# A change to a kernel

A Trainium2 kernel in raw Bass. Each change is traced through the code before it is run; then its result is given, and at the end why.

## The inputs

The reference program's inputs, by name, type and shape:

~~~text
x: float32 [4, 512, 256]
ctx_768: float32 [4, 512, 192]
L0_xattn_Wq: float32 [256, 1024]
L0_xattn_Wk: float32 [192, 1024]
L0_xattn_Wv: float32 [192, 1024]
L0_xattn_Wo: float32 [1024, 256]
L0_xattn_bo: float32 [256]
L0_xattn_q_down: float32 [256, 32]
L0_xattn_q_up: float32 [32, 1024]
L0_xattn_q_alpha: float32 [1]
L0_xattn_k_down: float32 [192, 32]
L0_xattn_k_up: float32 [32, 1024]
L0_xattn_k_alpha: float32 [1]
L0_xattn_v_down: float32 [192, 32]
L0_xattn_v_up: float32 [32, 1024]
L0_xattn_v_alpha: float32 [1]
L0_xattn_o_down: float32 [1024, 32]
L0_xattn_o_up: float32 [32, 256]
L0_xattn_o_alpha: float32 [1]
L0_xattn_Wk_ipa: float32 [192, 1024]
L0_xattn_Wv_ipa: float32 [192, 1024]
L0_ffn_wg1: float32 [256, 64]
L0_ffn_bg1: float32 [64]
L0_ffn_wg2: float32 [64, 8]
L0_ffn_w_in: float32 [8, 256, 512]
L0_ffn_w_out: float32 [8, 512, 256]
L1_xattn_Wq: float32 [256, 512]
L1_xattn_Wk: float32 [192, 512]
L1_xattn_Wv: float32 [192, 512]
L1_xattn_Wout: float32 [512, 256]
L1_xattn_bout: float32 [256]
L1_ffn_w_gate: float32 [1024, 256]
L1_ffn_w_up: float32 [1024, 256]
L1_ffn_w_down: float32 [256, 1024]
~~~

## The kernel

This version passes the check below. Parts that the changes do not touch are left out, as marked.

~~~python
from contextlib import ExitStack
import concourse.bass as bass
from concourse import mybir
F32 = mybir.dt.float32
FR = mybir.dt.float32r
BF16 = mybir.dt.bfloat16
F16 = mybir.dt.float16
I32 = mybir.dt.int32
U32 = mybir.dt.uint32
ALU = mybir.AluOpType
ACT = mybir.ActivationFunctionType
AX = mybir.AxisListType
P = 128
BANK = 512
B, N, D = 4, 512, 256
C = 192
CR = C // 2
QT = N // P
TILES = B * QT
KC = D // P
DH = 64
RANK = 32
EPS = 1e-5
# ... lines 24 to 29 left out
    def __init__(self, sem, per=1, by=None):
        self.sem, self.per, self.by = sem, per, by
# ... lines 32 to 37 left out
class Turn:
    def __init__(self, sem, base):
        self.sem, self.base = sem, base
def turn_of(stats, group, nc, name, total):
    made = stats["turns"].setdefault(group, {})
    if name not in made:
        made[name] = [stats["scope"].enter_context(nc.semaphore(f"{group}_{name}")), 0]
    turn = Turn(made[name][0], made[name][1])
    made[name][1] += total
    return turn
class Chain:
    def __init__(self, eng, sem, start=0):
        self.eng, self.sem, self.n = eng, sem, start
    def link(self, ins, by=0):
        self.n += 1
        ins.then_inc(self.sem, 1)
        self.eng.wait_ge(self.sem, self.n)
def bcast(ap, n):
    p, a = ap.shape
    return ap.rearrange("p (a o) -> p a o", o=1).broadcast_to([p, a, n])
def pool_copy(pool, out, in_, one):
    p, m, n = in_.shape
    return pool.tensor_tensor(out, in_, one[0:p, :].rearrange("p (a o) -> p a o", o=1).broadcast_to([p, m, n]), ALU.mult)
class ExpertWeights:
    E, H, PARTS, EARLY = 8, 512, 16, 10
    def __init__(self, nc, tag, stats, w):
        self.nc, self.tag, self.stats, self.w = nc, tag, stats, w
        self.room = ExitStack()
    def place(self):
        def sem(name):
            return self.stats["scope"].enter_context(self.nc.semaphore(f"{self.tag}_{name}"))
        E, H = self.E, self.H
        W = self.room.enter_context(self.nc.sbuf_tensor(f"{self.tag}_W", [P, E, 4, KC * H], F16))
        self.kinds = [W[:, :, n, :] if n % 2 == 0 else W[:, :, n, :].bitcast(BF16) for n in range(4)]
        self.WIN = [w.rearrange("p e (c n) -> p e c n", n=H) for w in self.kinds[0:2]]
        self.WOUT = [w.rearrange("p e (c n) -> p e c n", n=D) for w in self.kinds[2:4]]
        self.loaded = [sem(f"w_loaded{k}") for k in range(2)]
        self.rest_loaded = [sem(f"w_rest_loaded{k}") for k in range(2)]
        self.hi, self.split, self.split_v = sem("w_hi"), sem("w_split"), sem("w_split_v")
    def part(self, k):
        if k < self.EARLY:
            return k % 2, k // 2
        n = self.PARTS - self.EARLY
        return (k - self.EARLY) // (n // 2), self.EARLY // 2 + (k - self.EARLY) % (n // 2)
    def source(self, which, e):
        return self.w[("w_in", "w_out")[which]][e]
    def load(self, sp, k):
        which, e = self.part(k)
        if k >= 2:
            sp.wait_ge(self.split, 2 * (k - 1))
        src = self.source(which, e)
        sp.dma_start(self.raw[:, k % 2, :].rearrange("p (c n) -> p c n", n=src.shape[2]), src).then_inc(self.loaded[k % 2], 16)
    def half(self, j):
# ... lines 91 to 102 stand in the diff
        n = (self.PARTS - self.EARLY) // 2
        src = self.w[("w_in", "w_out")[which]][self.EARLY // 2:self.E]
        sp.dma_start(rest[:, which * n:(which + 1) * n, :].rearrange("p e (c n) -> p e c n", n=src.shape[3]),
                     src.rearrange("e p c n -> p e c n")).then_inc(self.rest_loaded[which], 16)
    def high(self, a, k, rest):
        which, e = self.part(k)
        a.wait_ge(self.rest_loaded[which], 16)
        a.activation(self.kinds[2 * which][:, e, :], rest[:, k - self.EARLY, :], ACT.Copy).then_inc(self.hi, 1)
    def low(self, v, k, rest):
        which, e = self.part(k)
        v.wait_ge(self.hi, 2 * self.EARLY + k - self.EARLY + 1)
        v.tensor_tensor(self.kinds[2 * which + 1][:, e, :], rest[:, k - self.EARLY, :], self.kinds[2 * which][:, e, :],
# ... lines 115 to 123 stand in the diff
    def place(self):
        def sb(name, shape, dt):
            return self.room.enter_context(self.nc.sbuf_tensor(f"{self.tag}_{name}", shape, dt, side="right"))
# ... lines 127 to 133 stand in the diff
            return self.stats["scope"].enter_context(self.nc.semaphore(f"{self.tag}_{name}"))
        self.loaded = [turn_of(self.stats, "attn", self.nc, f"w_{n}_loaded", 16) for n in "qkv"]
        self.sums_ready, self.scale, self.rounded, self.ready = (sem(f"w_{n}") for n in ("sums_ready", "scale", "rounded", "ready"))
        self.chain = sem("w_chain")
# ... lines 138 to 160 stand in the diff
    def round(self, a):
        a.wait_ge(self.scale, 1)
        for k in range(3):
            a.activation(self.raw[k][:, :], self.raw[k][:, :], ACT.Copy, bias=self.MAGIC,
                         scale=self.wr[:, k:k + 1]).then_inc(self.rounded, 1)
    def bound(self, v, k):
        v.wait_ge(self.rounded, k + 1)
        self.ch.link(v.tensor_scalar(self.raw[k][:, :], self.raw[k][:, :], self.MAGIC + 1.0, self.MAGIC - 1.0, ALU.min, ALU.max))
    def write(self, v, k):
        v.tensor_scalar(self.W[k][:, :], self.raw[k][:, :], self.MAGIC, None, ALU.subtract).then_inc(self.ready, 1)
def attention(nc, tag, X, ident, identh, stats, w, ctx_t, heads, ipa, scratch, x_in=None, routed=None, nxt=None, ffn=None):
    HD = heads * DH
    PAIRS = heads // 2
    OC = HD // P
    HALVES = HD // BANK
    U = PAIRS * QT
    G = B * U
    KEYS = N - IPA if ipa else N
    HIPA = heads * IPA
    RING, PRING, PTS, SLOTS, VBANKS = 3, 8, 4, 2, 4
# ... lines 181 to 189 stand in the diff
        at.setdefault(step, []).append((kind, b, k))
    for b in range(B):
        s0 = b * U
        for c in range(1, PAIRS):
            plan(s0 + 4 * c - 4, "q", b, c)
            plan(s0 + 4 * c - 2, "k", b, c)
        if ipa:
            for kt, u in enumerate((5, 7, 17, 19)):
                plan(s0 + u, "v", b, 2 * kt + 1)
            if b + 1 < B:
                for kt, u in enumerate((21, 23, 33, 35)):
                    plan(s0 + u, "v", b + 1, 2 * kt)
            plan(s0 + U + 3, "i", b, 0)
        if b + 1 < B:
            plan(s0 + U - 7, "x", b + 1, 0)
            plan(s0 + U - 5, "x", b + 1, 1)
            plan(s0 + U - 4, "q", b + 1, 0)
            plan(s0 + U - 2, "k", b + 1, 0)
        for half in range(HALVES):
            t0 = s0 + 16 * half + 22
            for qt in range(QT):
                plan(t0 + 2 * qt, "o", b, half * QT + qt)
                plan(t0 + 2 * qt + 3, "y", b, half * QT + qt)
    v_jobs = [("v", 0, 2 * kt) for kt in range(QT)] if ipa else [("v", b, kt) for b in range(B - 1) for kt in range(QT)]
    first = [("x", 0, 0), ("x", 0, 1), ("q", 0, 0), ("k", 0, 0)]
# ... lines 215 to 221 stand in the diff
    NV = len(v_jobs) + len(first)
    outs = [u for u in jobs if u[0] == "o"]
    OUT = {u: n for n, u in enumerate(outs)}
    ctx = ExitStack()
    first_out = ExitStack() if nxt else ctx
    with ctx:
        def sb(name, shape, dt, within=ctx):
            return within.enter_context(nc.sbuf_tensor(f"{tag}_{name}", shape, dt, side="right" if nxt and within is ctx else "left"))
        def sem(name, total):
            return turn_of(stats, "attn", nc, name, total)
        def ipa_sem(name):
            return sem(name, 0) if ipa else None
        def wait(eng, s, n):
            eng.wait_ge(s.sem, s.base + n)
        ps = ctx.enter_context(nc.psum_tensor(f"{tag}_ps", [P, 8, BANK], F32))
        S_BANK, O_BANK, PJ_BANK = 0, 4, 6
        PARTS = (("h", F16), ("l", BF16))
# ... lines 239 to 252 left out
        PT = [sb(f"PT{k}", [P, 2, 2 * QT, P], F16) for k in range(PTS)]
# ... lines 254 to 272 left out
        if nxt:
            first_out.close()
            nxt.place()
            nxt.raw = sb("wraw", [P, 2, nxt.E * P], F32)
        words = PHL[:, :, :, :].rearrange("p r s n -> p (r s n)").bitcast(F32)
        raw = [words[:, s * 2048:s * 2048 + 2 * HD] for s in range(2)]
# ... lines 279 to 297 left out
        w_loaded = [sem(f"w_{n}_loaded", 32 if ipa and n == "o" else 16) for n in WNAMES]
# ... lines 299 to 308 left out
        up_loaded = [ipa_sem(f"up_{n}_loaded") for n in WNAMES]
# ... lines 310 to 328 left out
        pt_loaded = [sem(f"pt_loaded{k}", 16 * TURNS * G // PTS) for k in range(PTS)]
# ... lines 330 to 333 left out
        pj_free = sem("pj_free", len(jobs))
        s_filled = sem("s_filled", G)
        max_ready = sem("max_ready", G)
        p_ready = sem("p_ready", 2 * G)
        pl_ready = sem("pl_ready", 2 * G)
        pv_done = sem("pv_done", G)
        o_rz = sem("o_rz", G // 2)
        o_ready = sem("o_ready", G // 2)
# ... lines 342 to 349 left out
        if ffn:
            ffn.signals()
        ln_links = ctx.enter_context(nc.semaphore(f"{tag}_ln_links"))
        def bank_of(u):
            n = JOB[u]
# ... lines 355 to 357 left out
        def _(sp):
            def weight(name):
                k = WNAMES.index(name)
                if k >= 2 and not (ipa and name == "o"):
                    wait(sp, w_split, k - 1)
                if ipa and name == "o":
                    wait(sp, up_split, 2)
                    for i in range(2):
                        sp.dma_start(late[i].rearrange("p (c n) -> p c n", n=D), w[name][:, 4 * i:4 * i + 4, :]).then_inc(w_loaded[k].sem, 16)
                    return
                sp.dma_start(raw[k % 2].rearrange("p (c n) -> p c n", n=w[name].shape[2]), w[name]).then_inc(w_loaded[k].sem, 16)
            def load_craw(b):
                if b == 1:
                    wait(sp, pj_filled, JOB["x", 0, 1] + 1)
# ... lines 372 to 383 left out
            def load_up(name):
                k = WNAMES.index(name)
                sp.dma_start(up_raw[name], w["up"][name]).then_inc(up_loaded[k].sem, 16)
            if ipa:
# ... lines 388 to 400 left out
                sp.dma_start(X[:, 0:QT, :], x_in[:, 0:QT, :]).then_inc(x_loaded.sem, 16)
                weight("k")
                weight("o")
                sp.dma_start(X[:, QT:TILES, :], x_in[:, QT:TILES, :]).then_inc(x_rest.sem, 16)
# ... lines 405 to 408 left out
                sp.dma_start(scratch["vwo"], VWOT.rearrange("p (c n) -> p c n", n=D)).then_inc(vwo_stored.sem, 16)
                wait(sp, vwo_stored, 16)
                load_vwo(0)
            else:
                weight("v")
# ... lines 414 to 419 stand in the diff
                weight("q")
                load_ct(2)
                load_ct(3)
                weight("o")
                sp.dma_start(bias[:, :], w["bias"]).then_inc(bias_loaded.sem, 16)
                wait(sp, mixed, 2)
                load_parts(1)
            for n in range(G):
                b, u = n // U, n % U
# ... lines 429 to 436 left out
                    sp.dma_start_transpose(out=PT[n % PTS][:, h:h + each, :, :].rearrange("p h k n -> p (h k) n"),
                                           in_=PHL[:, e:e + each, :, :].rearrange("p r s n -> p (r s n)")).then_inc(pt_loaded[n % PTS].sem, 16)
                if ipa and u == 29 and b + 2 < B:
                    wait(sp, pj_filled, JOB["x", b + 1, 1] + 1)
                    wait(sp, ct_stored[b], 16)
# ... lines 442 to 449 stand in the diff
                if ipa and u == 18 and b:
                    wait(sp, pj_filled, JOB["y", b - 1, 2 * QT - 1] + 1)
                    load_vwo(b)
                if n in LOAD_AT:
                    nxt.load(sp, LOAD_AT[n])
        @block.gpsimd
        def _(pool):
# ... lines 457 to 459 left out
            def lower(name):
                k = WNAMES.index(name)
                hi, lo = split_of[name]
                wait(pool, w_hi, k + 1)
                if ipa and name == "o":
                    for i in range(2):
                        c = slice(4 * i, 4 * i + 4)
                        last = pool.tensor_tensor(lo[:, c, :].rearrange("p c n -> p (c n)"), late[i],
                                                  hi[:, c, :].rearrange("p c n -> p (c n)"), ALU.subtract)
                    last.then_inc(w_split.sem, 1)
                    return
                pool.tensor_tensor(lo[:, :, :].rearrange("p c n -> p (c n)"), raw[k % 2],
                                   hi[:, :, :].rearrange("p c n -> p (c n)"), ALU.subtract).then_inc(w_split.sem, 1)
# ... lines 473 to 489 left out
            for n in range(G):
                b, u = n // U, n % U
# ... lines 492 to 498 left out
                if u == 8:
                    wait(pool, bias_loaded, 16)
                    wait(pool, xn_ready, b + 1)
                    xb = X[:, b * QT:(b + 1) * QT, :]
# ... lines 503 to 509 stand in the diff
            def lora(name):
                k = WNAMES.index(name)
                wait(pe, down_split, 1 if k == 0 else 2)
                wait(pe, up_split, k + 1)
# ... lines 514 to 516 left out
                for j in range(4):
# ... lines 518 to 522 left out
                    else:
                        kc, half = j // 2, j % 2
                        last = mm(ps[:, j, :], DS[:, d0 + kc * P:d0 + (kc + 1) * P], US[name][:, half * BANK:(half + 1) * BANK],
                                  start=True, stop=True)
                last.then_inc(lora_ready.sem, 1)
            def bank(u):
                n = JOB[u]
                ahead = VBANKS if n < NV else 2
                if n >= ahead:
                    wait(pe, pj_free, n - ahead + 1)
# ... lines 533 to 538 left out
            def project_v(b, k):
                kt, half = k // HALVES, k % HALVES
# ... lines 541 to 543 left out
                five(bank(("v", b, k)), lambda o, x, kc, s, a, z: mm(
                    o, t[:, x, kt * P:(kt + 1) * P], WV[s][:, kc, half * BANK:(half + 1) * BANK],
# ... lines 546 to 552 left out
            def project_q(b, c):
                if c == 0:
                    wait(pe, pj_free, JOB["x", b, 1] + 1)
# ... lines 556 to 576 left out
            def turn_out(b, k):
                half, qt = k // QT, k % QT
                wait(pe, o_ready, (b * U + 16 * (half + 1)) // 2)
                o = bank(("o", b, k))
                for c in range(4):
                    last = pe.transpose(o[:, c * P:(c + 1) * P], O[:, (b * HALVES + half) % 2, qt, c * P:(c + 1) * P], ident[:, :])
                last.then_inc(pj_filled.sem, 1)
            def project_y(b, k):
                half, qt = k // QT, k % QT
                wait(pe, pj_free, JOB["o", b, k] + 1)
                image = ipa and half == HALVES - 1
# ... lines 588 to 590 left out
                for c in range(4):
                    for n, (i, j) in enumerate(((0, 0), (0, 1), (1, 0))):
                        last = mm(o, OT[i][:, qt % 2, c, :], WO[j][:, 4 * half + c, :], start=(c == 0 and n == 0),
# ... lines 594 to 597 left out
            RUN = {"v": project_v, "x": turn_x, "q": project_q, "k": project_k, "o": turn_out, "y": project_y,
                   "i": lambda b, k: turn_image(b),
                   "s": lambda b, k: ffn.sums(pe, bank(("s", b, k))).then_inc(pj_filled.sem, 1)}
            def scores(n):
                c, qt = n // QT, n % QT
                if qt == 0:
                    wait(pe, pj_free, JOB["k", n // U, c % PAIRS] + 1)
# ... lines 605 to 612 left out
            def weigh(n):
# ... lines 614 to 617 left out
                if ipa and n % 16 == 0:
                    wait(pe, pj_free, JOB["v", b, 2 * (QT - 1) + n // 16 % 2] + 1)
                vh, vl = VH[b % len(VH)], VL[b % len(VH)]
                for h in range(2):
                    m = (2 * (n % 2) + h) * (DH + 1)
                    o = ps[:, O_BANK + n // 2 % 2, m:m + DH + 1]
                    for kt in range(QT):
                        r = slice(0, P - (N - KEYS) if kt == QT - 1 else P)
                        hi, lo = PT[n % PTS][r, h, kt, :], PT[n % PTS][r, h, QT + kt, :]
# ... lines 627 to 691 left out
        def _(a):
            def copy(out, in_, scale=1.0):
                return a.activation(out, in_, ACT.Copy, scale=scale)
            def w_high(name):
                k = WNAMES.index(name)
                if ipa:
                    wait(a, w_ready, k + 1)
                else:
                    wait(a, w_loaded[k], 16)
                hi = split_of[name][0]
                if ipa and name == "o":
                    for i in range(2):
                        last = copy(hi[:, 4 * i:4 * i + 4, :].rearrange("p c n -> p (c n)"), late[i])
                    last.then_inc(w_hi.sem, 1)
                    return
                copy(hi[:, :, :].rearrange("p c n -> p (c n)"), raw[k % 2]).then_inc(w_hi.sem, 1)
# ... lines 708 to 710 left out
            def up_high(name):
                k = WNAMES.index(name)
                wait(a, up_loaded[k], 16)
                copy(US[name], up_raw[name]).then_inc(up_hi.sem, 1)
            def filled(u):
                wait(a, pj_filled, JOB[u] + 1)
                return ps[:, bank_of(u), :]
            def high(u):
                kind, b, k = u
                if kind == "v":
                    kt, half = k // HALVES, k % HALVES
                    if ipa and b:
                        wait(a, pv_done, (b - 1) * U + 16 * half + 16)
                    m = BANK // DH
                    copy(VH[b % len(VH)][:, kt, half * m:(half + 1) * m, 0:DH],
# ... lines 726 to 734 left out
                if kind == "o":
                    n = OUT[u]
                    if n >= 2:
                        kind2, b2, k2 = outs[n - 2]
                        wait(a, pj_filled, JOB["y", b2, k2] + 1)
# ... lines 740 to 775 left out
                high(first[3])
                wait(a, vwo_filled, 1)
                copy(VWOT, ps[0:B * 2 * IPA, 2:6, :].rearrange("p a n -> p (a n)")).then_inc(vwo_copied.sem, 1)
            else:
                w_high("v")
# ... lines 781 to 786 stand in the diff
                for u in v_jobs[6:]:
                    high(u)
                high(first[0])
                high(first[1])
                w_high("o")
                for u in first[2:]:
                    high(u)
            for g in range(G + TAIL):
                if 1 <= g <= G:
# ... lines 796 to 799 left out
                if ipa and g % U == 1 and g > U:
                    b = g // U - 1
                    wait(a, ipa_sub, b + 1)
                    a.activation(SI2[:, b % 2, 0:QT * heads, :], SI2[:, b % 2, 0:QT * heads, :], ACT.Exp).then_inc(ipa_exp.sem, 1)
                if ipa and g % U == 4 and g // U + 1 < B:
# ... lines 805 to 812 stand in the diff
                wait(v, pj_hi, HI[u] + 1)
                return ps[:, bank_of(u), :]
            def merge(name):
                k = WNAMES.index(name)
                wait(v, w_loaded[k], 32 if name == "o" else 16)
# ... lines 818 to 824 left out
                v.scalar_tensor_tensor(out=raw[k % 2], in0=ps[:, 0:4, :].rearrange("p a n -> p (a n)"),
                                       scalar=alr[:, MERGE[name]:MERGE[name] + 1], in1=raw[k % 2], op0=ALU.mult,
                                       op1=ALU.add).then_inc(w_ready.sem, 1)
            def up_low(name):
                k = WNAMES.index(name)
                wait(v, up_hi, k + 1)
                r = slice(RANK, 2 * RANK)
                v.tensor_tensor(US[name][r, :], up_raw[name][r, :], US[name][r, :].bitcast(F32), ALU.subtract).then_inc(up_split.sem, 1)
            def down_low(k, cols):
                wait(v, down_hi, k + 1)
                r = slice(2 * RANK, 3 * RANK)
                v.tensor_tensor(DS[r, cols], down_raw[r, cols], DS[r, cols].bitcast(F32), ALU.subtract).then_inc(down_split.sem, 1)
            def lower(name):
                k = WNAMES.index(name)
                hi, lo = split_of[name]
                wait(v, w_hi, k + 1)
                v.tensor_tensor(lo[:, :, :].rearrange("p c n -> p (c n)"), raw[k % 2],
                                hi[:, :, :].rearrange("p c n -> p (c n)"), ALU.subtract).then_inc(w_split.sem, 1)
            def normalise_x(b):
                if ipa and b:
                    wait(v, ct_split, 2 * b + 2)
                for t in range(QT):
                    n = b * QT + t
                    last = v.tensor_scalar(xn[:, t, :], X[:, n, :], stats["mv"][:, n, 0:1], stats["rstd"][:, n:n + 1],
                                           ALU.subtract, ALU.mult)
                last.then_inc(xn_ready.sem, 1)
            def low(u):
                kind, b, k = u
                if kind == "v":
                    kt, half = k // HALVES, k % HALVES
                    m = BANK // DH
                    i = b % len(VH)
                    v.tensor_tensor(VL[i][:, kt, half * m:(half + 1) * m, :], hi_done(u).rearrange("p (h d) -> p h d", d=DH),
                                    VH[i][:, kt, half * m:(half + 1) * m, 0:DH], ALU.subtract).then_inc(pj_free.sem, 1)
                if kind == "x":
                    v.tensor_tensor(XT[1][:, k, :], hi_done(u), XT[0][:, k, :], ALU.subtract).then_inc(pj_free.sem, 1)
                if kind in "qk":
                    c = b * PAIRS + k
                    T, scale = (Q, SCALE) if kind == "q" else (K, 1.0)
                    v.scalar_tensor_tensor(out=T[:, c % SLOTS, 1, :], in0=hi_done(u), scalar=scale,
                                           in1=T[:, c % SLOTS, 0, :], op0=ALU.mult,
                                           op1=ALU.subtract).then_inc(pj_free.sem, 1)
                if kind == "o":
                    v.tensor_tensor(OT[1][:, k % 2, :, :].rearrange("p c n -> p (c n)"), hi_done(u),
                                    OT[0][:, k % 2, :, :].rearrange("p c n -> p (c n)"),
                                    ALU.subtract).then_inc(pj_free.sem, 1)
                if kind == "y":
                    wait(v, pj_filled, JOB[u] + 1)
                    wait(v, bias_added, b + 1)
                    xt = X[:, b * QT + k % QT, :]
                    v.tensor_tensor(xt, ps[:, bank_of(u), 0:D], xt, ALU.add).then_inc(pj_free.sem, 1)
                if kind == "s":
                    wait(v, pj_filled, JOB[u] + 1)
                    ffn.scales(v, ps[:, bank_of(u), :]).then_inc(pj_free.sem, 1)
                if kind == "i":
                    wait(v, pj_filled, JOB[u] + 1)
                    v.tensor_copy(PIT[:, :], ps[0:DH, bank_of(u), :]).then_inc(pj_free.sem, 1)
            def normalise(j):
                b, c, qp = j // (U // 2), j // 2 % PAIRS, j % 2
# ... lines 884 to 887 left out
                if group >= 2:
                    b2, half = (group - 2) // HALVES, (group - 2) % HALVES
                    wait(v, pj_filled, JOB["o", b2, half * QT + QT - 1] + 1)
# ... lines 891 to 896 left out
            def mix(b, first, last):
                for i in range(first, last):
# ... lines 899 to 904 left out
                    add = v.scalar_tensor_tensor(out=X[:, n, :], in0=yc[:, c, t, :], scalar=stats["gate"][:, c, n:n + 1],
                                                 in1=X[:, n, :], op0=ALU.mult, op1=ALU.add)
                    if t == QT - 1:
                        add.then_inc(mixed.sem, 1)
            def normal(t0, t1, part):
                spare = [stats[k][:, t0:t1] for k in ("ve", "sd", "tmp")] if ipa else [a[:, t0:t1] for a in lt]
                one, two, half_v = spare
                y, tiles = stats["rstd"][:, t0:t1], range(t0, t1)
                if part == 0 and not ipa:
                    wait(v, mixed, t1 // QT * 2)
                if part == 0:
                    for t in tiles:
                        last = v.bn_stats(stats["st"][:, t, :], X[:, t, :])
                    ln.link(last)
                if part == 1:
                    for t in tiles:
                        last = v.bn_aggr(stats["mv"][:, t, :], stats["st"][:, t, :])
                    ln.link(last)
                    ln.link(v.tensor_scalar(one, stats["mv"][:, t0:t1, 1], EPS, None, ALU.add))
                    v.tensor_scalar(half_v, one, -0.5, None, ALU.mult)
                    ln.link(v.tensor_scalar(two.bitcast(I32), one.bitcast(I32), 1, None, ALU.logical_shift_right))
                    ln.link(v.tensor_scalar(y.bitcast(I32), two.bitcast(I32), -1.0, float(0x5F3759DF), ALU.mult, ALU.add))
                if part == 2:
                    for _ in range(3):
                        ln.link(v.tensor_tensor(two, y, y, ALU.mult))
                        ln.link(v.tensor_tensor(one, two, half_v, ALU.mult))
                        ln.link(v.scalar_tensor_tensor(out=y, in0=one, scalar=1.5, in1=y, op0=ALU.add, op1=ALU.mult))
            ln = Chain(v, ln_links)
            if ipa:
                v.memset(VB[:, :, :, :, :], 0.0).then_inc(cleared.sem, 1)
                down_low(0, slice(0, 256))
# ... lines 936 to 939 left out
                v.tensor_tensor(WV[1][:, :, :].rearrange("p c n -> p (c n)"), raw[0],
                                WV[0][:, :, :].rearrange("p c n -> p (c n)"), ALU.subtract).then_inc(w_split.sem, 1)
                up_low("q")
                down_low(1, slice(256, 1792))
# ... lines 944 to 952 left out
                normal(0, QT, 0)
                normal(0, QT, 1)
# ... lines 955 to 957 left out
                for h in range(2):
                    r = slice(h * DH, (h + 1) * DH)
                    last = v.tensor_copy(VB[r, :, :, h, :], ps[r, 7, 0:OC * B * IPA].rearrange("p (c b t) -> p c b t", b=B, t=IPA))
                last.then_inc(ipa_kvc.sem, 1)
                normal(0, QT, 2)
# ... lines 963 to 966 left out
                lower("k")
                low(first[0])
                low(first[1])
                merge("o")
# ... lines 971 to 976 stand in the diff
                    mix(0, 2 * k, 2 * k + 2)
                    low(v_jobs[2 + k])
                for part in range(3):
                    normal(0, QT, part)
# ... lines 981 to 984 left out
            for g in range(G + TAIL + 1):
                for u in at.get(g - 1, []):
                    low(u)
                if g < G:
                    wait(v, s_filled, g + 1)
                    if ipa:
                        i = g % QT * heads + 2 * (g // QT % PAIRS)
                        v.tensor_copy(SI2[:, g // U % 2, i:i + 2, :], ps[:, S_BANK + 2 * (g % 2):S_BANK + 2 * (g % 2) + 2, KEYS:N])
                    v.tensor_reduce(nm[:, g % 4, :], ps[:, S_BANK + 2 * (g % 2):S_BANK + 2 * (g % 2) + 2, 0:KEYS], AX.X,
                                    ALU.max, negate=True).then_inc(max_ready.sem, 1)
                    nb = g // U + 1
                    if ipa and nb < B and g % U in (10, 12, 14):
                        if g == 10:
                            wait(v, x_rest, 16)
                        normal(nb * QT, (nb + 1) * QT, (g % U - 10) // 2)
                    if not ipa:
                        u, half = g % U, g % U // 8
                        if g < 4:
                            mix(1, 2 * g, 2 * g + 2)
                        if half and nb + 1 < B:
                            mix(nb + 1, u - 8, u - 7)
                        if nb < B and u in (4, 5, 6):
                            normal(nb * QT, (nb + 1) * QT, u - 4)
                    if g % U == U - 9 and nb < B:
                        normalise_x(nb)
                if ipa and G <= g < G + B - 1:
                    t0 = (g - G) * QT
                    if g == G:
                        wait(v, pj_free, JOB["y", B - 2, 2 * QT - 1] + 1)
# ... lines 1014 to 1033 stand in the diff
                    v.tensor_reduce(mi[:, :], o, AX.X, ALU.max).then_inc(ipa_max.sem, 1)
                    wait(v, ipa_max, g // U)
                    v.tensor_tensor(o, o, bcast(mi[:, :], IPA), ALU.subtract).then_inc(ipa_sub.sem, 1)
                if ipa and g % U == 2 and g > U:
                    b = g // U - 1
                    o = SI2[:, b % 2, 0:QT * heads, :]
                    wait(v, ipa_exp, b + 1)
                    v.tensor_reduce(mi[:, :], o, AX.X, ALU.add).then_inc(ipa_sum.sem, 1)
# ... lines 1042 to 1045 left out
def mixture(nc, tag, X, identh, stats, w, routed, weights):
    E, H, G = 8, 512, 64
# ... lines 1048 to 1051 left out
    PAIRS, SETS = TILES // 2, 4
    MAGIC = 1.5 * 2 ** 23
    ctx = ExitStack()
    with ctx:
        def sb(name, shape, dt):
            return ctx.enter_context(nc.sbuf_tensor(f"{tag}_{name}", shape, dt))
        def sem(name):
            return ctx.enter_context(nc.semaphore(f"{tag}_{name}"))
# ... lines 1060 to 1065 left out
        raw = sb("raw", [P, weights.PARTS - weights.EARLY, KC * H], F32)
# ... lines 1067 to 1069 left out
        wg1 = sb("wg1", [P, KC, G], F32)
        WG = [sb(f"WG{s}", [P, KC, P], dt) for s, dt in (("h", F16), ("l", BF16))]
        wg2 = sb("wg2", [G, E], F32)
        bg1 = sb("bg1", [G, 1], F32)
        GT = sb("GT", [G, 2, H], F32)
        L = sb("L", [P, TILES, E], F32)
        best = sb("best", [P, TILES, E], F32)
        which = sb("which", [P, TILES, E], U32)
# ... lines 1078 to 1084 left out
        ones = sb("ones", [P, P], BF16)
        before = sb("before", [P, P], BF16)
# ... lines 1087 to 1095 left out
        base = sb("base", [P, E], F32)
# ... lines 1097 to 1229 left out
        def _(pe):
# ... lines 1231 to 1279 left out
            pe.wait_ge(weights.split, 2 * weights.EARLY)
            pe.wait_ge(weights.split_v, weights.PARTS - weights.EARLY)
# ... lines 1282 to 1324 left out
        def _(a):
            def row_high(p):
                a.wait_ge(xn_ready, p + 1)
                a.activation(xhl[:, 2 * p:2 * p + 2, 0, :], xn[:, 2 * p:2 * p + 2, :], ACT.Copy).then_inc(rows_hi, 1)
            def gate_gelu(b):
# ... lines 1330 to 1332 left out
                a.activation(GT[:, b % 2, :], ps[0:G, Z_BANK + b % 2, :], ACT.Gelu, bias=bg1[:, :]).then_inc(g_ready, 1)
# ... lines 1334 to 1347 left out
            def h_high(i):
# ... lines 1349 to 1351 left out
                a.activation(hhl[:, i % HRING, 0, :].bitcast(BF16), hf[:, i % HRING, :], ACT.Copy).then_inc(h_hi, 1)
# ... lines 1353 to 1358 left out
        def _(v):
# ... lines 1360 to 1402 left out
            v.tensor_tensor(WG[1][:, :, 0:G], wg1[:, :, :], WG[0][:, :, 0:G], ALU.subtract).then_inc(wg_split, 1)
# ... lines 1404 to 1508 left out
def bit_ffn(nc, tag, X, stats, w, out):
    H = 1024
# ... lines 1511 to 1513 left out
    COUNT = float(H * D)
# ... lines 1515 to 1520 left out
    with ctx:
        def sb(name, shape, dt):
            return ctx.enter_context(nc.sbuf_tensor(f"{tag}_{name}", shape, dt))
        def sem(name):
            return ctx.enter_context(nc.semaphore(f"{tag}_{name}"))
        pg = ctx.enter_context(nc.psum_tensor(f"{tag}_pg", [P, GU, 2, BANK], F32))
        py = ctx.enter_context(nc.psum_tensor(f"{tag}_py", [P, 2, BANK], F32))
        WG, WU, WD = (a[:, :].rearrange("p (c n) -> p c n", n=n) for a, n in zip(w.W, (H, H, D)))
        ws = w.ws
# ... lines 1530 to 1562 left out
        def _(sp):
# ... lines 1564 to 1573 left out
            def store(t):
                sp.wait_ge(x_added, t + 1)
                sp.dma_start(out[:, t, :], X[:, t, :]).then_inc(stored, 16)
# ... lines 1577 to 1615 left out
        def _(pool):
# ... lines 1617 to 1626 left out
            def h_weigh(t):
                pool.wait_ge(h_scale, t + 1)
                pool.tensor_scalar(hm[:, 3, t:t + 1], hm[:, 2, t:t + 1], ws[:, 2:3], None, ALU.mult).then_inc(h_weight, 1)
# ... lines 1630 to 1648 left out
        def _(a):
            def x_round(t):
# ... lines 1651 to 1654 left out
                a.activation(xr[:, g % 2, t % GRP, :], xn[:, t, :], ACT.Copy, bias=MAGIC,
# ... lines 1656 to 1658 left out
            def silu(t, half):
                u = 2 * t + half
# ... lines 1661 to 1664 left out
            def h_round(t):
# ... lines 1666 to 1668 left out
                a.activation(hs[:, t % 2, :], h[:, t % HB, :, :].rearrange("p a n -> p (a n)"), ACT.Copy, bias=MAGIC,
# ... lines 1670 to 1680 left out
        def _(v):
# ... lines 1682 to 1685 left out
            def last_group():
                tiles = slice(NT - GRP, NT)
                one, two, half_v = (stats[k][:, tiles] for k in ("ve", "sd", "tmp"))
                y = stats["rstd"][:, tiles]
                for t in range(NT - GRP, NT):
                    last = v.bn_stats(stats["st"][:, t, :], X[:, t, :])
# ... lines 1692 to 1695 left out
                xc.link(v.tensor_scalar(one, stats["mv"][:, tiles, 1], EPS, None, ALU.add))
# ... lines 1697 to 1704 left out
            def x_max(g):
                tiles = slice(g * GRP, (g + 1) * GRP)
                v.wait_ge(xn_ready, (g + 1) * GRP)
                xc.link(v.tensor_reduce(xm[:, 0, tiles], xn[:, tiles, :], AX.X, ALU.max, apply_absolute_value=True))
                xc.link(v.tensor_scalar(xm[:, 0, tiles], xm[:, 0, tiles], EPS, None, ALU.max))
                xc.link(v.reciprocal(xm[:, 1, tiles], xm[:, 0, tiles]))
                v.tensor_scalar(xm[:, 1, tiles], xm[:, 1, tiles], QMAX, None, ALU.mult).then_inc(x_scale, 1)
            def x_weights(g):
                tiles = slice(g * GRP, (g + 1) * GRP)
                for k in range(2):
# ... lines 1715 to 1721 stand in the diff
            last_group()
            x_max(1)
            x_weights(1)
            def gate(t, half):
                u = 2 * t + half
# ... lines 1727 to 1729 left out
                v.scalar_tensor_tensor(out=h[:, t % HB, half, :], in0=pg[:, u % GU, 1, :], scalar=xm[:, 3, t:t + 1],
                                       in1=sg[:, u % GU, :], op0=ALU.mult, op1=ALU.mult).then_inc(h_ready, 1)
            def h_max(t):
                v.wait_ge(h_ready, 2 * t + 2)
                one = slice(t, t + 1)
                ch.link(v.tensor_reduce(hm[:, 0, one], h[:, t % HB, :, :], AX.XY, ALU.max, apply_absolute_value=True))
                ch.link(v.tensor_scalar(hm[:, 2, one], hm[:, 0, one], EPS, 1.0 / QMAX, ALU.max, ALU.mult))
                v.reciprocal(hm[:, 1, one], hm[:, 2, one]).then_inc(h_scale, 1)
            def add(t):
                v.wait_ge(y_filled, t + 1)
                v.wait_ge(h_weight, t + 1)
                v.scalar_tensor_tensor(out=X[:, t, :], in0=py[:, t % 2, 0:D], scalar=hm[:, 3, t:t + 1], in1=X[:, t, :],
# ... lines 1742 to 1752 left out
def network(nc, a, out):
    with ExitStack() as ctx:
        def sb(name, shape, dt):
            return ctx.enter_context(nc.sbuf_tensor(name, shape, dt))
        X = sb("X", [P, TILES, D], F32)
        ident = sb("ident", [P, P], F32)
        identh = sb("identh", [P, P], F16)
        stats = {
            "st": sb("ln_st", [P, TILES, 6], F32), "mv": sb("ln_mv", [P, TILES, 2], F32),
            "ve": sb("ln_ve", [P, TILES], F32), "rstd": sb("ln_rstd", [P, TILES], F32), "gate": sb("gate", [P, 2, TILES], F32),
            "one": sb("one", [P, 1], F32),
        }
# ... lines 1765 to 1768 left out
        with nc.Block() as block:
            @block.gpsimd
            def _(pool):
# ... lines 1772 to 1774 left out
                pool.affine_select(out=ident[:, :], in_=ident[:, :], compare_op=ALU.not_equal, fill=1.0, base=0,
# ... lines 1776 to 1781 left out
        def spare(name, shape, dt):
            return [nc.dram_tensor(f"{name}{b}", shape, dt).ap() for b in range(B)]
# ... lines 1784 to 1792 left out
        attention(nc, "A", X, ident, identh, stats, {
# ... lines 1794 to 1797 left out
        }, ctx_t, heads=16, ipa=True, scratch=scratch, x_in=a["x"].rearrange(tiles, p=P), nxt=weights)
        routed = {"parts": nc.dram_tensor("routed_rows", [(4 * TILES + 7) * P, D], F32).ap()}
        with weights.room:
            mixture(nc, "M", X, identh, stats, {
                "wg1": chunks(a["L0_ffn_wg1"], P), "wg2": a["L0_ffn_wg2"], "bg1": a["bg1"],
            }, routed, weights)
        ternary = TernaryWeights(nc, "W", stats, {
# ... lines 1805 to 1849 left out
~~~

## The check

Each version is built for the chip and then run in the instruction-level simulator with its race detector on. The run must end, and the outputs must be finite and agree with the reference within bounds. A version can fail by a data race, a semaphore race, a deadlock, NaN or inf, wrong values, a read of memory that it has not written, or a refusal by the build. The simulator fills memory that was never written with NaN and refuses most reads of bytes that still belong to an earlier tile. The race detector takes semaphore waits and drains, with what follows from them, as order. Queue order serves between TensorE's matmuls and transposes, except in the row-tile case below; on another engine it does not order a compute instruction's write after an earlier compute instruction's read, whatever the distance. It also counts as data races, when nothing orders them, two engines on one PSUM bank and 32-partition quadrant, reads included; two matmuls from different row tiles of one tiling mode into one bank and quadrant; and two Pool instructions in which different Q7 cores both read or both write the same 16 partitions, the cores being counted from each operand's start partition. A wait on an engine's compute instruction covers its earlier compute instructions. Most reads of SBUF or PSUM bytes last written under another tensor's name are refused, padding included.

## Change 1, to the kernel above

~~~diff
--- before.py
+++ after.py
@@ -91,12 +91,10 @@
         which, e = self.part(j // 2)
         c = slice(j % 2 * self.H, (j % 2 + 1) * self.H)
         return self.raw[:, j // 2 % 2, c], self.kinds[2 * which][:, e, c], self.kinds[2 * which + 1][:, e, c]
-    def half_high(self, a, j):
+    def half_split(self, pool, j):
         raw, hi, lo = self.half(j)
-        a.wait_ge(self.loaded[j // 2 % 2], 16 * (j // 4 + 1))
-        a.activation(hi, raw, ACT.Copy).then_inc(self.hi, 1)
-    def half_low(self, pool, j):
-        raw, hi, lo = self.half(j)
+        pool.wait_ge(self.loaded[j // 2 % 2], 16 * (j // 4 + 1))
+        pool.tensor_copy(hi, raw).then_inc(self.hi, 1)
         pool.wait_ge(self.hi, j + 1)
         pool.tensor_tensor(lo, raw, hi, ALU.subtract).then_inc(self.split, 1)
     def load_rest(self, sp, which, rest):
@@ -115,9 +113,7 @@
                         ALU.subtract).then_inc(self.split_v, 1)
 class TernaryWeights:
     COUNT, QMAX, MAGIC = float(D * 1024), 127.0, 1.5 * 2 ** 23
-    LOAD_AT = {24: 0, 28: 1, 32: 2}
-    SUM_AT = (40, 42, 44, 46, 50, 52)
-    SCALE_AT = 55
+    SCALE_AT = 3
     def __init__(self, nc, tag, stats, w):
         self.nc, self.tag, self.stats, self.w = nc, tag, stats, w
         self.room = ExitStack()
@@ -127,7 +123,7 @@
         H = 1024
         self.raw = [sb(f"raw{k}", [P, 2 * H], F32) for k in range(3)]
         self.W = [sb(f"W{n}", [P, 2 * H], BF16) for n in "GUD"]
-        self.ones, self.wsum = sb("ones", [P, P], F32), sb("wsum", [P, 8], F32)
+        self.ones, self.wsum = sb("ones", [P, P], F32), sb("wsum", [P, 4], F32)
         self.ws, self.wr = sb("ws", [P, 4], F32), sb("wr", [P, 4], F32)
     def signals(self):
         def sem(name):
@@ -138,23 +134,20 @@
     def load(self, sp, k):
         src = self.w[("gate", "up", "down")[k]]
         sp.dma_start(self.raw[k][:, :].rearrange("p (c n) -> p c n", n=src.shape[2]), src).then_inc(self.loaded[k].sem, 16)
-    def part_sum(self, v, i):
-        k, n = i // 2, slice(i % 2 * 1024, (i % 2 + 1) * 1024)
-        if i == 0:
-            v.memset(self.ones[:, :], 1.0)
-            v.memset(self.wsum[:, 6:8], 0.0)
-        if i % 2 == 0:
-            v.wait_ge(self.loaded[k].sem, self.loaded[k].base + 16)
-        last = v.tensor_reduce(self.wsum[:, i:i + 1], self.raw[k][:, n], AX.X, ALU.add, apply_absolute_value=True)
-        if i == 5:
-            last.then_inc(self.sums_ready, 1)
+    def clear(self, v):
+        v.memset(self.ones[:, :], 1.0)
+        v.memset(self.wsum[:, 3:4], 0.0).then_inc(self.sums_ready, 1)
+    def magnitudes(self, a):
+        for k in range(3):
+            a.wait_ge(self.loaded[k].sem, self.loaded[k].base + 16)
+            last = a.activation(self.W[k][:, :], self.raw[k][:, :], ACT.Abs, accum_out=self.wsum[:, k:k + 1])
+        last.then_inc(self.sums_ready, 1)
     def sums(self, pe, o):
-        pe.wait_ge(self.sums_ready, 1)
-        return pe.matmul(o[:, 0:8], self.ones[:, :], self.wsum[:, :], start=True, stop=True)
+        pe.wait_ge(self.sums_ready, 2)
+        return pe.matmul(o[:, 0:4], self.ones[:, :], self.wsum[:, :], start=True, stop=True)
     def scales(self, v, o):
         self.ch = Chain(v, self.chain)
-        self.ch.link(v.tensor_reduce(self.ws[:, :], o[:, 0:8].rearrange("p (k i) -> p k i", i=2), AX.X, ALU.add))
-        self.ch.link(v.tensor_scalar(self.ws[:, :], self.ws[:, :], 1.0 / self.COUNT, EPS, ALU.mult, ALU.max))
+        self.ch.link(v.tensor_scalar(self.ws[:, :], o[:, 0:4], 1.0 / self.COUNT, EPS, ALU.mult, ALU.max))
         v.reciprocal(self.wr[:, :], self.ws[:, :]).then_inc(self.scale, 1)
         v.wait_ge(self.scale, 1)
         return v.tensor_scalar(self.ws[:, 0:2], self.ws[:, 0:2], 1.0 / self.QMAX, None, ALU.mult)
@@ -181,9 +174,8 @@
     LAG = 4
     TURNS = 2 if ipa else 1
     TAIL = 13 + LAG
-    STATS_AT = (54, 60, G + 1)
     WNAMES = "vqko" if ipa else "vkqo"
-    HALF_AT = [b * U + u for b in range(1, B) for u in (9, 11, 13, 15, 25, 27, 29)][:2 * nxt.EARLY] if nxt else []
+    HALF_AT = [U + 4 * j for j in range(2 * nxt.EARLY)][:2 * nxt.EARLY] if nxt else []
     LOAD_AT = {HALF_AT[max(2 * k - 3, 0)] + (2 if k > 1 else 2 * k - 8): k for k in range(nxt.EARLY)} if nxt else {}
     at = {}
     def plan(step, kind, b, k):
@@ -215,7 +207,7 @@
     if not ipa:
         first = first[:2] + [("v", B - 1, 0), ("v", B - 1, 1)] + first[2:] + [("v", B - 1, 2), ("v", B - 1, 3)]
     if ffn:
-        plan(ffn.SCALE_AT, "s", B - 1, 0)
+        plan(ffn.SCALE_AT, "s", 0, 0)
     jobs = v_jobs + first + [u for s in sorted(at) for u in at[s]]
     JOB = {u: n for n, u in enumerate(jobs)}
     HI = {u: n for n, u in enumerate([u for u in jobs if u[0] not in "iys"])}
@@ -414,6 +406,8 @@
                 load_ct(0)
                 weight("k")
                 load_ct(1)
+                for k in range(3):
+                    ffn.load(sp, k)
                 for s, n in routed["stored"]:
                     sp.wait_ge(s, n)
                 load_parts(0)
@@ -442,8 +436,6 @@
                     load_craw(b + 2)
                 if ipa and u == 12 and b + 1 < B:
                     store_ct(b + 1)
-                if ffn and n in ffn.LOAD_AT:
-                    ffn.load(sp, ffn.LOAD_AT[n])
                 if not ipa and u == 4 and b + 2 < B:
                     wait(sp, mixed, 2 * (b + 2))
                     load_parts(b + 2)
@@ -503,7 +495,7 @@
                     pool.tensor_tensor(xb, xb, bias[:, :].rearrange("p (o n) -> p o n", o=1).broadcast_to([P, QT, D]),
                                        ALU.add).then_inc(bias_added.sem, 1)
                 if n in HALF_AT:
-                    nxt.half_low(pool, HALF_AT.index(n))
+                    nxt.half_split(pool, HALF_AT.index(n))
         @block.tensor
         def _(pe):
             mm = pe.matmul
@@ -781,6 +773,7 @@
                 w_high("k")
                 for u in v_jobs[:6]:
                     high(u)
+                ffn.magnitudes(a)
                 for s, n in routed["stored"]:
                     a.wait_ge(s, n)
                 w_high("q")
@@ -805,8 +798,6 @@
                     ct_high(g // U + 1)
                 if ffn and g == G + 1:
                     ffn.round(a)
-                if g in HALF_AT:
-                    nxt.half_high(a, HALF_AT.index(g))
         @block.vector
         def _(v):
             def hi_done(u):
@@ -971,6 +962,7 @@
                 low(first[2])
                 low(first[3])
             else:
+                ffn.clear(v)
                 for u in v_jobs[:2]:
                     low(u)
                 for k in range(4):
@@ -1014,20 +1006,21 @@
                     normal(t0, t0 + QT, 0)
                 if ipa and G + B - 1 <= g < G + B + 1:
                     normal(0, TILES - QT, g - G - B + 2)
-                if ffn and g in STATS_AT:
-                    done = STATS_AT.index(g)
-                    wait(v, pj_free, JOB["y", done, QT - 1] + 1)
-                    normal(done * QT, (done + 1) * QT, 0)
+                for done in range(B - 1):
+                    if ffn and g == G + 1:
+                        wait(v, pj_free, JOB["y", done, QT - 1] + 1)
+                        normal(done * QT, (done + 1) * QT, 0)
                 if ffn and G + 2 <= g < G + 4:
                     normal(0, TILES - QT, g - G - 1)
+                if ffn and g == G + 4:
+                    ffn.bound(v, 0)
+                    ffn.write(v, 0)
                 if LAG < g < G + LAG + 2 and (g - LAG) % 2 == 0:
                     normalise((g - LAG) // 2 - 1)
-                if ffn and g in ffn.SUM_AT:
-                    ffn.part_sum(v, ffn.SUM_AT.index(g))
-                if ffn and g in (G + 5, G + 10):
-                    ffn.bound(v, (g - G) // 5 - 1)
                 if ffn and g in (G + 8, G + 12):
-                    ffn.write(v, (g - G) // 4 - 2)
+                    ffn.bound(v, (g - G) // 4 - 1)
+                if ffn and g == G + 10:
+                    ffn.write(v, 1)
                 if ipa and g % U == 0 and g:
                     o = SI2[:, (g // U - 1) % 2, 0:QT * heads, :]
                     wait(v, max_ready, g)
@@ -1715,7 +1708,6 @@
                     last = v.tensor_scalar(xm[:, 2 + k, tiles], xm[:, 0, tiles], ws[:, k:k + 1], None, ALU.mult)
                 xc.link(last)
             mean(0, NT - GRP)
-            w.bound(v, 2)
             w.write(v, 2)
             x_max(0)
             x_weights(0)
~~~

### Trace

1. The hunks in order.
 - `half_split`: Pool makes both hi and lo. It touches `hi`, `split`, `loaded` and `kinds`.
 - `SCALE_AT = 3`; `LOAD_AT` and `SUM_AT` go.
 - `wsum` becomes [P, 4].
 - `part_sum` is replaced by `clear` (DVE) and `magnitudes` (ACT, `accum_out`). `sums` waits for 2. `scales` drops a reduce.
 - `STATS_AT` goes; `HALF_AT` becomes every fourth step from U.
 - The "s" job moves to b=0, step 3.
 - SP issues `ffn.load(sp, 0..2)` in the preamble; the in-loop loads go.
 - Pool calls `half_split`; ACT calls `ffn.magnitudes` in the preamble and loses `half_high`.
 - DVE calls `ffn.clear`; the tail's stats, bounds and writes are rearranged; `w.bound(v, 2)` leaves the FFN.

2. `half_split`, with heads=16: PAIRS=8, U=32, G=128. `HALF_AT` is 32, 36, ..., 108. `LOAD_AT` gives load 0 at 24, load 1 at 26, load 2 at 32+4+2=38, load 3 at 46, load 9 at 92+2=94. The keys are distinct. Half j=0 waits `loaded[0]` for 16, j=2 waits `loaded[1]` for 16, j=4 waits `loaded[0]` for 32, and j=18 (k=9) waits `loaded[1]` for 16*(18//4+1)=80, the fifth odd load. Load 2 waits `split` for 2, meaning j=0 and j=1 are done, so raw slot 0 is free. Load 9 waits for 16, which j=15 at step 92 supplies. No cycle appears.

3. Is lo ordered after hi on Pool? `pool.wait_ge(self.hi, j + 1)` stands between them, and at that time only Pool increments `hi`. F32 in and F16 out of SBUF is an ordinary Pool copy. PE later waits `weights.split` for `2 * weights.EARLY`, which covers the hi copies as earlier Pool instructions. What the first-phase buffers under `W` hold at step 32 instead of 41 depends on lines left out.

4. The "s" job, in the attention with `ffn`. The later timing constants (`ffn.SCALE_AT` 55 in the old code, last steps near G) fit 8 heads: U=16, G=64, HALVES=1. Step 3 otherwise has no job (q and k fall on even steps 0, 2, 4), so the job is simply inserted; `JOB`, `bank_of` and `pj_free` follow the list, and `HI` excludes "s". DVE runs it at g=4.

5. `sums_ready`: `clear` gives 1 and the last `magnitudes` gives 1; `sums` waits for 2, the total, so neither can stand in for the other. `wsum` columns 0 to 2 come from ACT and column 3 from DVE: all four are written. `scales` then reads `o[:, 0:4]`; column 3 becomes EPS, so its reciprocal is finite. The in-place `ws` write comes after `v.wait_ge(self.scale, 1)`.

6. `round` overwrites `raw[k]`, which `magnitudes` read on the same engine. Could that be a write after an unordered read? `a.wait_ge(self.scale, 1)` follows PE's sums, which follow `sums_ready` from ACT, so the order is closed. DVE's `write` over `W[k]` comes after `rounded`, hence after the Abs output.

7. Tail: g=G+4 does bound 0 and write 0; G+8 bound 1; G+10 write 1; G+12 gives 12//4-1=2, bound 2; write 2 is in the FFN. Each bound is linked before its write. Stats at G+1=65: the last y of b=2 is planned at 32+22+6+3=63 and DVE serves it at g=64, so the `pj_free` waits are met.

8. Now the preamble loads and their semaphores. `TernaryWeights.signals` has `self.loaded = [turn_of(self.stats, "attn", self.nc, f"w_{n}_loaded", 16) for n in "qkv"]`. Attention's own is `w_loaded = [sem(f"w_{n}_loaded", ...) for n in WNAMES]`, where `sem` is `turn_of(stats, "attn", nc, name, total)`. The group and names agree, so `turn_of` returns the same hardware semaphores. With base R for attention's turn, `ffn.signals()` comes later and gets base R+16.
 - `ffn.load(0)` raises `w_q_loaded`, `ffn.load(1)` raises `w_k_loaded`, and `ffn.load(2)` raises `w_v_loaded`.

9. Does the shared turn still hold in order? Formerly the ternary loads were issued at n=24, 28, 32, long after attention had consumed v, k and q. Now SP issues:
 - `weight("v")`, `load_ct(0)`, `weight("k")`, `load_ct(1)`, then `ffn.load` 0, 1, 2, and only later `weight("q")`.
 - `ffn.load` has no wait, and `weight` waits only for index 2 and up.

10. Take k. ACT's `w_high("k")` does `wait(a, w_loaded[k], 16)`, i.e. `w_k_loaded` >= R+16. Two DMAs may be in flight: weight k into `raw[1]` (+16) and `ffn.load(1)` (+16). The Trainium skill, on why a DMA increments by 16, says the increments are one per engine as each finishes, that two in-flight DMAs sharing a semaphore let an early completion fill the other's count, and that a queue does not order completion. So R+16 can be made of, say, 10 from weight k and 6 from the ternary load, while part of `raw[1]` is still unwritten. The v semaphore has the same shape with `ffn.load(2)`.

11. Does some wait close this? Between `weight("k")` and `ffn.load(1)` the printed lines have only `load_ct(1)`, whose body is left out; nothing printed makes SP wait for ACT's `w_high("k")`. The `routed["stored"]` waits come after the ternary loads. So the k wait stays open.

12. For q: `weight("q")` comes after `ffn.load(0)`. `magnitudes` waits for base+16 = R+32, which needs both DMAs. Could this hang? SP reaches `weight("q")` after `load_parts(0)` and `w_split` >= 1, which needs only `w_high("v")` and its lower, both before `magnitudes`. No hang. ACT's later `w_high("q")` at R+16 follows its own R+32, so data is right there.

13. Aliasing of ternary `raw` with mixture store buffers, since the loads now precede the `stored` waits, cannot be judged: the placement lines are left out.

14. Ranking: the arithmetic and tail hold. The fault is the shared `w_k_loaded` and `w_v_loaded`, where attention's 16-wait can be met by the ternary load's increments. It comes in the preamble of the attention with `ffn`, and a detector tracking which increments meet a wait should report it as a semaphore race there. A data race on `raw[1]` would be the consequence of the same fault, so the semaphore report is the likelier first one.

Verdict before the run: it fails with a semaphore race (chance of passing: 5 in 100).

### Result

The version failed with a semaphore race.

~~~text
SemaphoreRace: Activation (I-18852) waits for semaphore $109 attn_w_v_loaded >= 32, which can be met by SP (I-15573) (incremented it to 32) and also by SP (I-15579) (incremented it to 48): on hardware the wait may pass after either.
~~~

## Trying a fix

Step 10 found it, in its v form. Attention's turn on `attn_w_v_loaded` starts at 16; ACT's wait for 32 counts `weight("v")` (I-15573), while `ffn.load(sp, 2)` (I-15579) makes 48, ordered after neither. k and q share the slip; the loads need ordering or another count.

~~~diff
--- before.py
+++ after.py
@@ -129,5 +129,5 @@
         def sem(name):
             return self.stats["scope"].enter_context(self.nc.semaphore(f"{self.tag}_{name}"))
-        self.loaded = [turn_of(self.stats, "attn", self.nc, f"w_{n}_loaded", 16) for n in "qkv"]
+        self.loaded = [turn_of(self.stats, "attn", self.nc, "w_v_loaded", 48)] * 3
         self.sums_ready, self.scale, self.rounded, self.ready = (sem(f"w_{n}") for n in ("sums_ready", "scale", "rounded", "ready"))
         self.chain = sem("w_chain")
@@ -140,5 +140,5 @@
     def magnitudes(self, a):
         for k in range(3):
-            a.wait_ge(self.loaded[k].sem, self.loaded[k].base + 16)
+            a.wait_ge(self.loaded[k].sem, self.loaded[k].base + 48)
             last = a.activation(self.W[k][:, :], self.raw[k][:, :], ACT.Abs, accum_out=self.wsum[:, k:k + 1])
         last.then_inc(self.sums_ready, 1)
@@ -407,4 +407,5 @@
                 weight("k")
                 load_ct(1)
+                wait(sp, w_loaded[0], 16)
                 for k in range(3):
                     ffn.load(sp, k)
~~~

SP now waits for v's 16 before the ternary loads, so their increments follow the ones that ACT's wait counts. All three use v's semaphore, and `magnitudes` waits for their full 48; k and q return to attention alone. No semaphore is added, and v needs nothing later, so no deadlock. The remaining risk is a hidden fault: ternary buffers written before the `routed["stored"]` waits may overlap mixture's store sources, whose placement is left out. Chance of passing: 66 in 100.

The patched version passed the check.

The run reports no race on the v semaphore, nor on the k semaphore, whose race was read from the code and named by no message. It also shows that the placement the forecast feared breaks nothing in the check; the patched version was not run on a chip. "k and q share the slip" is false for q: by step 12, `w_high("q")` follows Activation's own wait for both loads. The patch cures the fault. In return, SP waits for `weight("v")` to land before it issues the ternary loads, and the first Abs waits for all three loads.

## Why change 1 failed

An increment that a wait does not count is safe when it is ordered after the wait or after the increments that the wait counted. The message reports one that is ordered after neither. The Trainium skill's page "DMA: Bandwidth & Descriptors" adds that, of two DMAs in flight on one semaphore, the early completions of one can fill the other's count. In the passing kernel `LOAD_AT = {24: 0, 28: 1, 32: 2}` kept the ternary loads in the loop, behind the `w_split` wait of `weight("o")`, which follows ACT's waits for v and k. A chip could copy part of `raw[0]` stale; not run.

The trace in hindsight. Steps 8 to 10 decided it. Step 10 worked the k semaphore and gave v as "the same shape"; the message names v.

Step 11 is false in "the printed lines have only `load_ct(1)`": `ffn.load(sp, 0)` also lies between `weight("k")` and `ffn.load(sp, 1)`. It carries no wait, so the conclusion stands.

Step 4 inferred 8 heads. Step 11 rests on the unseen body of `load_ct`, and steps 3 and 13 left placement open. The patched version passes with the ternary loads still ahead of the `routed["stored"]` waits and the new `HALF_AT` unchanged, which settles the placement doubts for the check. It does not test step 12's hang question: there `magnitudes` waits on v's semaphore, no longer on `weight("q")`.

To carry over. When a DMA is moved earlier, look up every other user of its completion semaphore: turns that share one semaphore by base offset are safe where the later turn's DMA is ordered after the earlier turn's waits, or after the increments that those waits count. Where it is ordered after neither, its increments can meet those waits early, unless the waiting engine has already waited for both DMAs, as for q here.
